# Gated cross-attention followed by a routed eight-expert feed-forward layer

A Trainium2 kernel in raw Bass, and a series of changes to it. Each change is traced through the code, then its result is given.

Each engine runs its own in-order program through the same 75 steps of `pipeline(step)`, and a tile of 128 token rows moves from stage to stage as the step number grows. `pe` does the projections, scores, value products and expert layers into PSUM, `act` and `dve` move and transform the results, `pool` does the rotary arithmetic and indirect DMAs, and `sp` issues the key loads and most of the weight loads. For 32 tiles the attention result is added into `x_all` and normalised, and each row is routed to an expert in five groups of tiles. From step `F0` = 33 the sorted rows pass through the experts' two layers, overlapping the last attention tiles. Buffers are rings of two to twenty slots, and only explicit semaphore counts order one engine against another.

## The inputs

The reference program's inputs, by name, type and shape:

~~~text
x: float32 [64, 64, 128]
ctx_1024: float32 [64, 64, 128]
mask_Bx1xS2_if1: int32 [64, 1, 64]
g_xattn: float32 [1]
g_ffn: float32 [1]
L0_xattn_Wq: float32 [128, 128]
L0_xattn_bq: float32 [128]
L0_xattn_Wk: float32 [128, 128]
L0_xattn_bk: float32 [128]
L0_xattn_Wv: float32 [128, 128]
L0_xattn_bv: float32 [128]
L0_xattn_Wo: float32 [128, 128]
L0_xattn_bo: float32 [128]
L0_ffn_W1: float32 [8, 128, 512]
L0_ffn_b1: float32 [8, 512]
L0_ffn_W2: float32 [8, 512, 128]
L0_ffn_b2: float32 [8, 128]
L0_ffn_Wr: float32 [128, 8]
L0_ffn_br: float32 [8]
~~~

## The kernel

This version passes the check below. Parts that the changes do not touch are left out, as marked.

~~~python
import math
from contextlib import ExitStack
import numpy as np
import concourse.bass as bass
from concourse import mybir
F32 = mybir.dt.float32
F16 = mybir.dt.float16
I32 = mybir.dt.int32
ALU = mybir.AluOpType
ACT = mybir.ActivationFunctionType
AX = mybir.AxisListType
PE_ENGINE, SP_ENGINE = mybir.EngineType.PE, mybir.EngineType.SP
P = 128
B, S, D = 64, 64, 128
H, HD = 16, 8
T = B * S // P
NE, FF = 8, 512
FC = FF // P
NS = T + NE - 1
NA = 4
STK = 32
ROW_MASK = 25
MASKED = -60000.0
SCALE = 1.0 / math.sqrt(HD)
EPS = 1e-5
OUT_OF_RANGE = 8192
RING = 4
VRING = 5
GOT = 20
W_SCALE = 64.0
QX = D + NE
ROW = 144
R_LOGIT, R_MEAN, R_VAR, R_STD, R_GATE, R_ID = 128, 136, 137, 138, 139, 140
CAP = 33 * P
SORTED = NE * CAP + P
GRP = 4
CHUNKS = ((0, 4), (4, 8), (8, 16), (16, 24), (24, 32))
GROUPS = ((0, 6), (6, 13), (13, 20), (20, 27), (27, 32))
EARLY = 2
SPLIT = GROUPS[EARLY][1]
N1 = math.ceil((SPLIT * P - NE * (P - 1)) / P)
N2 = NS - N1
PACK = 8
W1N, W2N = math.ceil(N1 / PACK), math.ceil(N2 / PACK)
F0 = SPLIT + 13
STEPS = F0 + NS + 3
FRING = 20
C_ID, C_COS, C_SIN, C_IOTA, C_REV, C_POW, C_EPS, C_OCT, NCF = 0, 128, 136, 144, 184, 192, 193, 194, 202
K_ID, K_TRI, K_ONE, K_EXP, K_SEL, K_BASE, NCH = 0, 128, 256, 384, 1408, 2432, 2440
def constants():
# ... lines 51 to 60 left out
    f[:, C_COS:C_COS + HD] = np.tile(c, (P // S, 1))
    f[:, C_SIN:C_SIN + HD] = np.tile(s, (P // S, 1))
# ... lines 63 to 81 left out
def wait(eng, sem, n):
    if n > 0:
        eng.wait_ge(sem, n)
def alone(eng, passed):
    eng.sem_inc(passed, 1)
def build(nc, x, ctx_t, mask, g_x, g_f, Wq, bq, Wk, bk, Wv, bv, Wo, bo, W1, W1r, W2, b2, Wr, br,
          x_t, WoN, const_f, const_h, const_i, rows, out):
    stack = ExitStack()
    with stack:
        def sb(name, shape, dt=F32):
            return stack.enter_context(nc.sbuf_tensor(name, shape, dt))
        def sem(name):
            return stack.enter_context(nc.semaphore(name))
# ... lines 95 to 152 left out
        WIN = 2 * H * STK + 8
# ... lines 154 to 203 left out
        ps = [stack.enter_context(nc.psum_tensor(f"ps{i}", [P, 1024], F32)) for i in range(4)]
# ... lines 205 to 260 left out
        def chunk_of(t):
            return next(c for c, (a, b) in enumerate(CHUNKS) if a <= t < b)
        def heads(a, first, n):
            return a[:, first:first + n * STK].rearrange("p (h r) -> p h r", r=STK)
        def q_stack(par):
            return heads(stk[:, par, :], 0, H)
        def k_stack(par):
            return heads(stk[:, par, :], H * STK + 8, H)
        def over_h(a, n):
            return a.rearrange("p (o d) -> p o d", o=1).broadcast_to([P, n, HD])
        def pipeline(step):
            for i in range(STEPS):
                step(i)
        def live(t):
            return 0 <= t < T
        def tile(u):
            return 0 <= u < NS
        def t_bank(u):
            return 6 if u < 4 else 6 + u % 2
        def y_bank(u):
            return 5 if u < 4 else (5, 0)[u % 2]
        def pair(u):
            return (u + N1 % 2) // 2
        def pair_count(u, ring):
            return 16 * sum(1 for v in range(NS) if pair(v) % ring == pair(u) % ring and pair(v) <= pair(u))
        def out_step(u):
            return F0 + 5 + u // 2 if u < 3 else min(max(SCATTER_AT) - 2 + u, STEPS - 1)
        def used(which, u):
            return max((v + 1 for v in range(u) if which(v) == which(u)), default=0)
        def sum_at(g):
            return (GROUPS[g][0] if g < len(GROUPS) else T) + g
        def oh_at(g):
            return slice(sum_at(g) + 1, sum_at(g + 1))
        GROUP_AT = {b - 1 + 5: g for g, (a, b) in enumerate(GROUPS)}
        STATS_AT = {i: (4 + 2 * i, 5 + 2 * i) if i < 4 else (i + 8,) for i in range(T - 8)}
        RSTD_AT = {1: 1, 3: 2, 7: 3, 11: 4, 15: 5, 19: 6, 23: 7}
        SCATTER_AT = {**{i: 1 for i in (*range(14, 20), *range(21, 30))}, 30: 2, 31: 2, 32: 1, 35: 3, 36: 2, 37: 2, 40: 3, 41: 2}
        EXPERT_AT = {4 + 3 * e: e for e in range(NE)}
# ... lines 299 to 323 left out
            def rows_of(c):
                a, b = CHUNKS[c]
                sp.dma_start(x_all[:, a:b, 0:D], x_d[:, a:b, :]).then_inc(s_x[c], 16)
# ... lines 327 to 332 left out
            def step(i):
                t = i - 1
                if live(t):
                    s, par = t % RING, t % 2
                    sp.wait_ge(kT_ev, t + 1)
                    alone(sp, sp_passed)
                    if t < RING:
                        sp.wait_ge(s_kz if t < 2 else s_kz2, 1)
                        alone(sp, sp_passed)
                    wait(sp, st_done, t - RING + 1)
                    alone(sp, sp_passed)
                    for g in range(4):
                        r = slice(STK * g, STK * g + STK)
                        sp.dma_start(kbd[r, s, g // 2, :, g % 2, :],
                                     kT[r, par, :, :].rearrange("p a (b k) -> p (a b) k", b=2)).then_inc(kbd_ld[s], 16)
                if i in (3, 9, 15):
                    columns_of(2 + (i - 3) // 6)
                if i in (5, 11, 17):
                    context_of(2 + (i - 5) // 6)
                if i in (6, 12):
                    rows_of(3 + (i - 6) // 6)
                if i == 2:
                    sp.dma_start(ids[:, :], const_i).then_inc(s_ids, 16)
                if i == 14:
                    sp.wait_ge(s_zb, 1)
                    alone(sp, sp_passed)
                    for r in (0, 32):
                        sp.dma_start(b2_f[r:r + NE, :], b2).then_inc(s_bld, 16)
                if i in EXPERT_AT:
                    e = EXPERT_AT[i]
                    wait(sp, s_w1lo, e - 1)
                    alone(sp, sp_passed)
                    sp.dma_start(w1_f[:, e % 2, :], W1[e, :, :]).then_inc(s_w1ld[e % 2], 16)
                    sp.dma_start(w1_r[:, e % 2, :], W1r[e, :, :]).then_inc(s_w1ld[e % 2], 16)
                if i - 1 in EXPERT_AT:
                    e = EXPERT_AT[i - 1]
                    sp.dma_start(w2_f[:, e, :, :], W2[e, :, :].rearrange("(c p) d -> p c d", p=P)).then_inc(s_w2ld, 16)
# ... lines 370 to 410 left out
        def _(pool):
            pool.memset(avg[:, :], 1.0 / P).then_inc(s_avg, 1)
            pool.memset(vx[:, :, :, :, :], 0.0).then_inc(s_vz, 1)
            pool.memset(kbd[:, 0:2, :, :, :, :], 0.0).then_inc(s_kz, 1)
            pool.wait_ge(s_cf, 16)
            def rstd_of(c):
# ... lines 417 to 429 left out
            def scatter():
# ... lines 431 to 435 left out
                pool.indirect_dma_start(
                    out=rows, out_offset=bass.IndirectOffsetOnAxis(ap=dest_i[:, t:t + 1], axis=0),
                    in_=x_all[:, t, :], in_offset=None,
                    bounds_check=SORTED - 1, oob_is_err=False).then_inc(g_sent[t >= SPLIT], 16)
                sent[0] += 1
            def step(i):
                t = i - 1
                if live(t):
                    par = t % 2
                    pool.wait_ge(hi_done, 2 * t + 2)
                    wait(pool, stk_done, t - 1)
                    f = rot[:, par, :].rearrange("p (h d) -> p h d", d=HD)
                    win = heads(stk[:, par, :], 0, 2 * H)
                    pool.tensor_tensor(win[:, :, 16:24], f, win[:, :, 8:16], ALU.subtract).then_inc(lo_done, 1)
                for _ in range(SCATTER_AT.get(i, 0)):
                    scatter()
                t = i
                if live(t):
                    par = t % 2
                    pool.wait_ge(qe_ev, t + 1)
                    pool.wait_ge(k_ev, t + 1)
                    wait(pool, hi_done, 2 * t - 2)
                    wait(pool, lo_done, t - 1)
                    f = qk[:, par, :].rearrange("p (h d) -> p h d", d=HD)
                    swapped = qk[:, par, :].rearrange("p (c two) -> p c two", two=2)[:, :, ::-1]
                    sin_p = sin_t.rearrange("p (o c two) -> p o c two", o=1, two=2).broadcast_to([P, 2 * H, HD // 2, 2])
                    pool.tensor_tensor(rot[:, par, :].rearrange("p (h d) -> p h d", d=HD), f, over_h(cos_t, 2 * H),
                                       ALU.mult).then_inc(rope1, 1)
                    pool.tensor_tensor(rot_s[:, par, :].rearrange("p (h c two) -> p h c two", c=HD // 2, two=2),
                                       qk[:, par, :].rearrange("p (h c two) -> p h c two", c=HD // 2, two=2)[:, :, :, ::-1],
                                       sin_p, ALU.mult).then_inc(rope2, 1)
                    pool.wait_ge(rope2, t + 1)
                    pool.tensor_tensor(rot[:, par, :], rot[:, par, :], rot_s[:, par, :], ALU.add).then_inc(rope_done, 1)
                if i in RSTD_AT:
                    rstd_of(RSTD_AT[i])
                if i in GROUP_AT:
                    rstd2_of(GROUP_AT[i])
                if i == 4:
                    pool.memset(blank[:, :], 0.0).then_inc(s_blank, 1)
                    pool.wait_ge(s_blank, 1)
                    pool.memset(blank_i[:, R_ID:R_ID + 1], OUT_OF_RANGE).then_inc(s_blank, 1)
                    pool.memset(x_all[:, :, R_ID:ROW], 0.0).then_inc(s_idc, 1)
                for u in range(NS):
                    if out_step(u) != i:
                        continue
                    pool.wait_ge(f_fin, u + 1)
                    alone(pool, pool_passed)
                    pool.indirect_dma_start(
                        out=out_d, out_offset=bass.IndirectOffsetOnAxis(ap=got_i[:, u % GOT, R_ID:R_ID + 1], axis=0),
                        in_=fin[:, u % FRING, :], in_offset=None,
                        bounds_check=B * S - 1, oob_is_err=False).then_inc(f_st[pair(u) % (FRING // 2)], 16)
            pipeline(step)
            for s in range(FRING // 2):
                pool.wait_ge(f_st[s], 16 * sum(1 for u in range(NS) if pair(u) % (FRING // 2) == s))
        @block.scalar
        def _(act):
            a, b = CHUNKS[0]
            act.dma_start(xt_all[:, a:b, :], xt_d[:, a:b, :]).then_inc(s_xt[0], 16)
            act.dma_start(ct_all[:, a:b, :], ct_d[:, a:b, :]).then_inc(s_xt[0], 16)
            act.dma_start(wkv[:, D:2 * D], Wv).then_inc(s_wkv, 16)
            act.dma_start(cf[:, :], const_f).then_inc(s_cf, 16)
            act.dma_start(ch[:, 0:K_EXP + P], const_h[:, 0:K_EXP + P]).then_inc(s_const, 16)
            a, b = CHUNKS[1]
            act.dma_start(xt_all[:, a:b, :], xt_d[:, a:b, :]).then_inc(s_xt[1], 16)
            act.dma_start(ct_all[:, a:b, :], ct_d[:, a:b, :]).then_inc(s_xt[1], 16)
            act.wait_ge(s_wkv, 32)
            act.activation(wkv[:, 0:D], wk_t[:, :], ACT.Copy, scale=W_SCALE).then_inc(s_ks, 1)
            def values(t, b):
                v_ps = ps_kv[:, D:2 * D].rearrange("p (j hh d) -> p j hh d", hh=2, d=HD)
                for hh in range(2):
                    act.activation(vx[64 * hh:64 * hh + 64, t % VRING, b, :, 16 * hh:16 * hh + HD],
                                   v_ps[64 * b:64 * b + 64, :, hh, :], ACT.Copy).then_inc(v_ev, 1)
            def step(i):
                t = i
                if live(t):
                    par = t % 2
                    act.wait_ge(qe_ev, t + 1)
                    act.activation(x_all[:, t, R_LOGIT:R_LOGIT + NE], ps_lx, ACT.Copy).then_inc(lx_ev, 1)
                    if t == 0:
                        act.wait_ge(s_mb, 2)
                    wait(act, rope2, t - 1)
                    act.activation(qk[:, par, D:2 * D], ps_kv[:, 0:D], ACT.Identity, scale=mask_s[:, t:t + 1]).then_inc(k_ev, 1)
                    if t == 0:
                        act.wait_ge(s_z1, 5)
                    wait(act, stk_done, t - 1)
                    act.activation(k_stack(par)[:, :, ROW_MASK], mask_b[:, t:t + 1].broadcast_to([P, H]), ACT.Copy
                                   ).then_inc(mrow, 1)
                    wait(act, pv_done, t - VRING + 1)
                    if t == 0:
                        act.wait_ge(s_v1, 2)
                    values(t, 0)
                t = i - 3
                if live(t):
                    act.wait_ge(mxT_done, t + 1)
                    wait(act, st_done, t - 1)
                    act.activation(mxT[:, t % 2, :], ps_mx, ACT.Copy).then_inc(mxT_ev, 1)
                t = i
                if live(t):
                    values(t, 1)
                if i == 1:
                    act.wait_ge(s_late, 48)
                    act.activation(tg[:, :], gates[:, :], ACT.Tanh).then_inc(s_tg, 1)
                t = i - 1
                if live(t):
                    act.wait_ge(stk_done, t + 1)
                    if t >= 2:
                        act.wait_ge(kbd_ld[(t - 2) % RING], ((t - 2) // RING + 1) * 64)
                    act.activation(kT[:, t % 2, :, :].rearrange("p a n -> p (a n)"), ps_stk[:, NA * P:2 * NA * P], ACT.Copy
                                   ).then_inc(kT_ev, 1)
                    wait(act, st_done, t - RING + 1)
                    act.activation(qT[:, t % RING, :, :].rearrange("p a n -> p (a n)"), ps_stk[:, 0:NA * P], ACT.Copy
                                   ).then_inc(qT_ev, 1)
                t = i - 3
                if live(t):
                    act.wait_ge(st_done, t + 1)
                    wait(act, pv_done, t - 1)
                    act.activation(pr[:, t % 2, :, :, :].rearrange("p j b q -> p (j b q)"), ps_st[:, :], ACT.Exp,
                                   scale=SCALE).then_inc(p_rdy, 1)
                if t == T - 1:
                    act.activation(warm[:, :], gates[:, :], ACT.Gelu)
                t = i - 4
                if live(t):
                    act.wait_ge(onT_done, t + 1)
                    wait(act, op_done, t - 1)
                    act.activation(onT[:, t % 2, :], ps_onT, ACT.Copy).then_inc(onT_ev, 1)
                u = i - F0
                if tile(u):
                    act.wait_ge(f_T, u + 1)
                    wait(act, f_h, u - 1)
                    act.activation(gT[:, u % 2, 0, :], bank[t_bank(u)][:, 0:P], ACT.Copy).then_inc(f_hi, 1)
                if i - 2 in EXPERT_AT:
                    e = EXPERT_AT[i - 2]
                    act.wait_ge(s_w1c, e + 1)
                    act.activation(w1_h[:, e, :], w1_f[:, e % 2, :], ACT.Copy, scale=W_SCALE).then_inc(s_w1hi, 1)
                if i - 2 in GROUP_AT:
                    g = GROUP_AT[i - 2]
                    a, b = GROUPS[g]
                    act.wait_ge(g_dif, g + 1)
                    act.activation(lexp[:, a:b, :], ldif[:, a:b, :], ACT.Exp).then_inc(g_exp, 1)
                u = i - F0 - 1
                if tile(u):
                    act.wait_ge(f_h, u + 1)
                    wait(act, f_y, u - 1)
                    act.activation(hT[:, u % 2, :, :].rearrange("p c n -> p (c n)"), bank[2 + u % 2], ACT.Gelu,
                                   scale=1.0 / W_SCALE).then_inc(f_gelu, 1)
            pipeline(step)
        @block.tensor
        def _(pe):
# ... lines 584 to 586 left out
            pe.matmul(bank[0][:, 0:D], avg[:, :], wq_t[:, :], start=True, stop=True)
            pe.matmul(bank[0][:, D:QX], avg[:, :], wr_n[:, :], start=True, stop=True).then_inc(s_means, 1)
            def rank_of(g):
                a, b = GROUPS[g]
                n = b - a
                pe.wait_ge(g_oh, g + 1)
                pe.wait_ge(g_sum, g + 1)
                wait(pe, g_read, g)
                o = ps_rank[:, 0:n * NE].rearrange("p (t e) -> p t e", e=NE)
                pe.matmul(o, tri_h, oh[:, oh_at(g), :], start=True, stop=False)
                for m in range(n - 1):
                    k = n - 1 - m
                    pe.matmul(o[:, m + 1:n, :], ones_h,
                              oh[:, sum_at(g) + 1 + m:sum_at(g) + 2 + m, :].broadcast_to([P, k, NE]), start=False, stop=False)
                mm = pe.matmul(o, ones_h, oh[:, sum_at(g):sum_at(g) + 1, :].broadcast_to([P, n, NE]), start=False, stop=True)
                if g in (EARLY, len(GROUPS) - 1):
                    mm = pe.matmul(ps_end, ones_h, oh[:, sum_at(g + 1), :], start=True, stop=True)
                mm.then_inc(g_rank, 1)
            experts, words = {}, {}
            def expert_numbers(u):
                if u in (0, N1):
                    a, b = (0, W1N) if u < N1 else (W1N, W1N + W2N)
                    pe.wait_ge(g_te, 1 if u < N1 else 2)
                    words.update(enumerate(nc.values_load_multi_w_load_instructions(
                        te_w[0:1, a:b], engines=[PE_ENGINE], min_val=0, max_val=8 ** PACK - 1,
                        skip_runtime_bounds_check_because="eight digits of 0 to 7, each a sum of seven comparisons")[1]))
                v = u if u < N1 else u - N1
                experts[u] = pe.snap((words[v // PACK] >> (3 * (v % PACK))) & 7)
            def rows_transposed(u):
                if u == 0:
                    pe.wait_ge(s_w1lo, NE)
                    pe.wait_ge(s_w2ld, 16 * NE)
                    pe.wait_ge(s_bh, 3)
                    pe.wait_ge(v_ev, 4 * T)
                if u == 5:
                    pe.wait_ge(on_done, T)
                pe.wait_ge(f_z, u + 1)
                if u < 6:
                    wait(pe, f_lo, used(t_bank, u))
                pe.transpose(bank[t_bank(u)][:, 0:P], z[:, u % 2, :], ident).then_inc(f_T, 1)
            def first_layer(u):
                e, par = experts[u], u % 2
                if u == 0:
                    pe.wait_ge(mx_done, T)
                pe.wait_ge(f_lo, u + 1)
                for c in range(FC):
                    o = bank[2 + par][:, P * c:P * c + P]
                    w_h = w1_h[:, bass.ds(e, 1), P * c:P * c + P].rearrange("p o n -> p (o n)")
                    w_l = w1_l[:, bass.ds(e, 1), P * c:P * c + P].rearrange("p o n -> p (o n)")
                    pe.matmul(o, w_h, gT[:, par, 0, :], start=True, stop=False)
                    pe.matmul(o, w_h, gT[:, par, 1, :], start=False, stop=False)
                    mm = pe.matmul(o, w_l, gT[:, par, 0, :], start=False, stop=True)
                mm.then_inc(f_h, 1)
            def second_layer(u):
                e, par = experts.pop(u), u % 2
                if u == 5:
                    pe.wait_ge(p_rdy, T)
                pe.wait_ge(f_gelu, u + 1)
                if u < 6 or u == NS - 1:
# ... lines 646 to 649 left out
                for c in range(FC):
                    mm = pe.matmul(o, hT[:, par, c, :], w2_f[:, bass.ds(e, 1), c, :].rearrange("p o n -> p (o n)"),
                                   start=False, stop=(c == FC - 1))
                mm.then_inc(f_y, 1)
            def step(i):
                t = i
                if live(t):
# ... lines 657 to 663 left out
                    if t == CHUNKS[c][0]:
                        pe.wait_ge(s_xt[c], 32)
                    wait(pe, v_ev, 4 * t)
                    wait(pe, lx_ev, t)
                    pe.matmul(ps_qx, xt_all[:, t, :], wqx[:, :], start=True, stop=True)
                    pe.matmul(ps_kv, ct_all[:, t, :], wkv[:, :], start=True, stop=False)
                    pe.matmul(ps_kv[:, 0:D], pick, bk_h[:, :], start=False, stop=True).then_inc(qkv_done, 1)
                t = i - 5
                if live(t):
                    pe.wait_ge(onT_ev, t + 1)
                if i - 3 in GROUP_AT:
                    if not live(t):
                        pe.wait_ge(x2_done, T)
                    rank_of(GROUP_AT[i - 3])
                if live(t):
                    pe.matmul(ps_op, pick, c_h[:, :], start=True, stop=False)
                    pe.matmul(ps_op, onT[:, t % 2, :], wo_x[:, :], start=False, stop=True).then_inc(op_done, 1)
                t = i - 4
                if live(t):
                    s, par = t % VRING, t % 2
                    pe.wait_ge(p_rdy, t + 1)
                    pe.wait_ge(v_ev, t * 4 + 4)
                    if t == 0:
                        pe.wait_ge(s_cs, 2)
                    wait(pe, on_done, t)
                    for j in range(8):
                        for b in range(2):
                            mm = pe.matmul(ps_o[S * b:S * b + S, 32 * j:32 * j + 32], pr[:, par, j, b, :], vx[:, s, b, j, :],
                                           start=True, stop=True)
                    mm.then_inc(pv_done, 1)
                if live(i - 5):
                    pe.wait_ge(x2_done, i - 4)
                if i - 3 in GROUP_AT and live(i - 5):
                    pe.wait_ge(g_read, GROUP_AT[i - 3] + 1)
                t = i - 3
                if live(t):
                    pe.wait_ge(mx_done, t + 1)
                    pe.transpose(ps_mx, mx[:, t % 2, :], ident_h).then_inc(mxT_done, 1)
                t = i - 1
                if live(t):
                    par = t % 2
                    pe.wait_ge(hi_done, 2 * t + 2)
                    pe.wait_ge(lo_done, t + 1)
                    pe.wait_ge(mrow, t + 1)
                    wait(pe, qT_ev, t)
                    for w in range(2):
                        first = w * (H * STK + 8)
                        for a in range(NA):
                            c = (w * NA + a) * P
                            mm = pe.transpose(ps_stk[:, c:c + P], stk[:, par, first + a * P:first + a * P + P], ident_h)
                    mm.then_inc(stk_done, 1)
                t = i - 3
                if live(t):
                    s, par = t % RING, t % 2
                    if t == 0:
                        pe.wait_ge(s_const2, 16)
                    pe.wait_ge(mxT_ev, t + 1)
                    wait(pe, p_rdy, t)
                    for j in range(8):
                        pe.matmul(ps_st[:, P * j:P * j + P], sel_h[:, j, :], mxT[:, par, :], start=True, stop=False)
                        for b in range(2):
                            c = P * j + S * b
                            mm = pe.matmul(ps_st[:, c:c + S],
                                           kbd[:, s, j % 2, 2 * (j // 2) + b, :, :].rearrange("p h k -> p (h k)"),
                                           qT[:, s, j // 2, S * b:S * b + S], start=False, stop=(b == 1))
                    mm.then_inc(st_done, 1)
                t = i - 4
                if live(t):
                    pe.wait_ge(on_done, t + 1)
                    pe.transpose(ps_onT, on[:, t % 2, :], ident).then_inc(onT_done, 1)
                t = i - 2
                if live(t):
                    s = t % RING
                    pe.wait_ge(kbd_ld[s], (t // RING) * 64 + 64)
                    pe.wait_ge(qT_ev, t + 1)
                    wait(pe, mx_done, t)
                    for a in range(NA):
                        for b in range(2):
                            mm = pe.matmul(ps_s[S * b:S * b + S, 2 * P * a:2 * P * a + 2 * P], qT[:, s, a, S * b:S * b + S],
                                           kbd[:, s, :, 2 * a + b, :, :].rearrange("p w h k -> p w (h k)"),
                                           start=True, stop=True)
                    mm.then_inc(s_done, 1)
                if i == 1:
                    pe.wait_ge(s_vo, 64)
                    pe.matmul(bank[7][:, 0:NE], wo_n[:, :], id_wr[:, P:QX], start=True, stop=True).then_inc(s_wox, 1)
                if i == 2:
                    pe.wait_ge(s_prep, 5)
                    pe.wait_ge(s_wow, 2)
                    pe.wait_ge(s_idw, 1)
                    pe.matmul(bank[7][:, P:P + QX], c_bc[:, :], id_wr[:, :], start=True, stop=True).then_inc(s_c, 1)
                if tile(i - F0):
                    rows_transposed(i - F0)
                if tile(i - F0 - 1):
                    first_layer(i - F0 - 1)
                if tile(i - F0):
                    expert_numbers(i - F0)
                if tile(i - F0 - 2):
                    second_layer(i - F0 - 2)
            pipeline(step)
        @block.vector
        def _(dve):
            dve.memset(bk_f[:, :], 0.0).then_inc(s_z0, 1)
            dve.memset(bk_h[:, :], 0.0).then_inc(s_z1, 1)
            dve.memset(stk[:, :, :], 0.0).then_inc(s_z1, 1)
            dve.wait_ge(s_z1, 2)
            for par in range(2):
                dve.memset(q_stack(par)[:, :, ROW_MASK:ROW_MASK + 1], 1.0).then_inc(s_z1, 1)
            dve.memset(mx[:, :, :], 0.0).then_inc(s_z1, 1)
            dve.memset(kbd[:, 2:RING, :, :, :, :], 0.0).then_inc(s_kz2, 1)
            dve.wait_ge(s_z1, 5)
            def stats_of(t):
                if t == CHUNKS[chunk_of(t)][0]:
                    dve.wait_ge(s_x[chunk_of(t)], 16)
                dve.bn_stats(st6[:, t % 2, :], x_all[:, t, 0:D]).then_inc(bn_s, 1)
                dve.wait_ge(bn_s, t + 1)
                dve.bn_aggr(mv[:, t, :], st6[:, t % 2, :]).then_inc(bn_a, 1)
                if t % GRP == GRP - 1:
                    dve.wait_ge(bn_a, t + 1)
                    ts = slice(t + 1 - GRP, t + 1)
                    dve.tensor_scalar(rvar[:, ts, :], mv[:, ts, 1:2], EPS, None, ALU.add).then_inc(rv1, 1)
            for t in range(GRP):
                stats_of(t)
            dve.wait_ge(s_vz, 1)
            for hh in range(2):
                dve.memset(vx[64 * hh:64 * hh + 64, :, :, :, 16 * hh + HD:16 * hh + HD + 1], 1.0).then_inc(s_v1, 1)
            dve.wait_ge(s_means, 1)
            dve.tensor_tensor(wqx[:, 0:D], wq_t[:, :], bank[0][:, 0:D], ALU.subtract).then_inc(s_wc, 1)
            dve.tensor_tensor(wqx[:, D:QX], wr_n[:, :], bank[0][:, D:QX], ALU.subtract).then_inc(s_wc, 1)
            dve.tensor_tensor(id_wr[:, P:QX], wr_n[:, :], bank[0][:, D:QX], ALU.subtract).then_inc(s_wc, 1)
            dve.wait_ge(s_kb, 32)
            up, low = slice(0, 64), slice(32, 64)
# ... lines 795 to 805 left out
            def output_bias():
                dve.wait_ge(s_cf, 16)
                dve.wait_ge(s_vo, 64)
                dve.tensor_copy(id_wr[:, 0:P], ident).then_inc(s_idw, 1)
                dve.tensor_tensor(c_tmp[:, :], wo_n[:, :], bv_bc[:, :], ALU.mult).then_inc(s_prep, 1)
                dve.wait_ge(s_prep, 1)
                dve.tensor_reduce(c_col[:, 0:1], c_tmp[:, :], AX.X, ALU.add).then_inc(s_prep, 1)
                dve.wait_ge(s_prep, 2)
                dve.tensor_scalar(c_col[:, 1:2], c_col[:, 0:1], bo_col[:, :], None, ALU.add).then_inc(s_prep, 1)
                dve.wait_ge(s_prep, 3)
                dve.wait_ge(s_tg, 1)
                dve.tensor_scalar(c_col[:, 2:3], c_col[:, 1:2], tg[:, 0:1], None, ALU.mult).then_inc(s_prep, 1)
                dve.wait_ge(s_prep, 4)
                dve.tensor_scalar(c_bc[:, :], ones_h, c_col[:, 2:3], None, ALU.mult).then_inc(s_prep, 1)
                dve.tensor_scalar(wo_x[:, 0:D], wo_t[:, :], tg[:, 0:1], None, ALU.mult).then_inc(s_wow, 1)
                dve.wait_ge(s_wox, 1)
                dve.tensor_scalar(wo_x[:, D:QX], bank[7][:, 0:NE], tg[:, 0:1], None, ALU.mult).then_inc(s_wow, 1)
            def output_bias_halves():
                dve.wait_ge(s_c, 1)
                dve.wait_ge(s_cz, 1)
                dve.tensor_copy(c_h[up, :], bank[7][up, P:P + QX]).then_inc(s_cs, 1)
                dve.wait_ge(s_cs, 1)
                dve.tensor_tensor(c_h[low, :], bank[7][low, P:P + QX], c_h[low, :], ALU.subtract).then_inc(s_cs, 1)
            def expert_biases():
                dve.wait_ge(s_bld, 32)
                dve.tensor_copy(b2_h[:, :], b2_f[:, :]).then_inc(s_bh, 1)
                dve.wait_ge(s_bh, 1)
                lo = slice(32, 32 + NE)
                dve.tensor_tensor(b2_h[lo, :], b2_f[lo, :], b2_h[lo, :], ALU.subtract).then_inc(s_bh, 1)
                dve.memset(z[:, :, D - 1:D], 1.0).then_inc(s_bh, 1)
# ... lines 836 to 840 left out
            def over_e(a, n):
                return a.rearrange("p (t o) -> p t o", o=1).broadcast_to([P, n, NE])
            def over_t(a, n):
                return a.rearrange("p (o e) -> p o e", o=1).broadcast_to([P, n, NE])
            def group(g):
                a, b = GROUPS[g]
                return slice(a, b), b - a
            def route_var(g):
                ts, n = group(g)
                dve.wait_ge(bn2_a, GROUPS[g][1])
                dve.tensor_scalar(rvar2[:, ts, :], x_all[:, ts, R_VAR:R_VAR + 1], EPS, None, ALU.add).then_inc(g_var, 1)
            def route_scaled(g):
                ts, n = group(g)
                dve.wait_ge(g_std, g + 1)
                dve.tensor_tensor(logit[:, ts, :], x_all[:, ts, R_LOGIT:R_LOGIT + NE],
                                  x_all[:, ts, R_STD:R_STD + 1].broadcast_to([P, n, NE]), ALU.mult).then_inc(r_logit, 1)
# ... lines 857 to 867 left out
            def route_dif(g):
                ts, n = group(g)
                dve.wait_ge(r_logit, 3 * g + 3)
                dve.tensor_tensor(ldif[:, ts, :], logit[:, ts, :], over_e(lmax[:, ts], n), ALU.subtract).then_inc(g_dif, 1)
# ... lines 872 to 885 left out
            def route_count(g):
                dve.wait_ge(g_oh, g + 1)
                wait(dve, g_sum, g)
                with nc.allow_low_precision(reason="whole numbers up to 33 * 8 + 32"):
                    dve.tensor_reduce(oh[:, sum_at(g + 1), :], oh[:, sum_at(g):sum_at(g + 1), :].rearrange("p t e -> p e t"),
                                      AX.X, ALU.add).then_inc(g_sum, 1)
            def route_place(g):
                ts, n = group(g)
                dve.wait_ge(g_rank, g + 1)
                if g in (EARLY, len(GROUPS) - 1):
                    k = int(g > EARLY)
                    dve.tensor_copy(end_f[:, k, :], ps_end).then_inc(g_end, 1)
                    if k == 1:
                        dve.tensor_copy(end_i[:, :], ps_end).then_inc(g_endi, 1)
                dve.tensor_tensor(place[:, ts, :], ps_rank[:, 0:n * NE].rearrange("p (t e) -> p t e", e=NE),
                                  oh[:, oh_at(g), :], ALU.mult).then_inc(g_read, 1)
# ... lines 902 to 939 left out
            def og(a, n):
                return a.rearrange("p (o n) -> p o n", o=1).broadcast_to([1, n, NE - 1])
# ... lines 942 to 952 left out
            def tile_offsets(k):
                n, ts, tc = table_span(k)
                then(dve.tensor_reduce(off_f[:, 0, ts], off_c[:, ts, :], AX.X, ALU.add))
                if k == 0:
                    dve.scalar_tensor_tensor(out=off_i[:, ts], in0=cf[0:1, C_IOTA:C_IOTA + n], scalar=float(P),
                                             in1=off_f[:, 0, ts], op0=ALU.mult, op1=ALU.add).then_inc(g_off, 1)
                else:
                    then(dve.tensor_tensor(off_f[:, 1, ts], first[:, ts], off_f[:, 0, ts], ALU.add))
# ... lines 961 to 976 left out
            def step(i):
                before, after, third = (GROUP_AT.get(i - n) for n in (1, 2, 3))
                u = i - F0
                if tile(u):
                    s = u % GOT
                    dve.wait_ge(f_got[pair(u) % (GOT // 2)], pair_count(u, GOT // 2))
                    wait(dve, f_T, u - 1)
                    dve.tensor_scalar(z[:, u % 2, 0:D - 1], got[:, s, 0:D - 1], got[:, s, R_MEAN:R_MEAN + 1],
                                      got[:, s, R_STD:R_STD + 1], ALU.subtract, ALU.mult).then_inc(f_z, 1)
                u = i - F0 - 1
                if tile(u):
                    dve.wait_ge(f_hi, u + 1)
                    wait(dve, f_h, u - 1)
                    dve.tensor_tensor(gT[:, u % 2, 1, :], bank[t_bank(u)][:, 0:P], gT[:, u % 2, 0, :], ALU.subtract
                                      ).then_inc(f_lo, 1)
                t = i
                if live(t):
# ... lines 994 to 998 left out
                    dve.scalar_tensor_tensor(out=qk[:, t % 2, 0:D], in0=ps_q, scalar=rstd[:, t, :], in1=bq_bc[:, :],
                                             op0=ALU.mult, op1=ALU.add).then_inc(qe_ev, 1)
                t = i - 5
                if live(t):
                    dve.wait_ge(op_done, t + 1)
                    dve.tensor_tensor(x_all[:, t, 0:QX], ps_op, x_all[:, t, 0:QX], ALU.add).then_inc(x2_done, 1)
                if third is not None:
                    route_place(third)
                t = i - 5
                if live(t):
                    dve.wait_ge(x2_done, t + 1)
                    dve.bn_stats(st6b[:, t % 2, :], x_all[:, t, 0:D]).then_inc(bn2_s, 1)
                    dve.wait_ge(bn2_s, t + 1)
                    dve.bn_aggr(x_all[:, t, R_MEAN:R_MEAN + 2], st6b[:, t % 2, :]).then_inc(bn2_a, 1)
                if i in GROUP_AT:
                    route_var(GROUP_AT[i])
                t = i - 4
                if live(t):
                    dve.wait_ge(pv_done, t + 1)
                    wait(dve, on_done, t - 1)
                    o_ps = ps_o.rearrange("p (h c) -> p h c", c=16)
                    dve.reciprocal(rden[:, t % 2, :], o_ps[:, :, HD]).then_inc(rden_done, 1)
                    dve.wait_ge(rden_done, t + 1)
                    wait(dve, onT_done, t - 1)
                    dve.tensor_tensor(on[:, t % 2, :].rearrange("p (h d) -> p h d", d=HD), o_ps[:, :, 0:HD],
                                      rden[:, t % 2, :].rearrange("p (h o) -> p h o", o=1).broadcast_to([P, H, HD]),
                                      ALU.mult).then_inc(on_done, 1)
                if i - 2 in EXPERT_AT:
                    e = EXPERT_AT[i - 2]
                    dve.wait_ge(s_w1ld[e % 2], 32 * (e // 2 + 1))
                    dve.tensor_tensor(w1_f[:, e % 2, :], w1_f[:, e % 2, :], w1_r[:, e % 2, :], ALU.subtract).then_inc(s_w1c, 1)
                if i - 3 in EXPERT_AT:
                    e = EXPERT_AT[i - 3]
                    dve.wait_ge(s_w1hi, e + 1)
                    dve.scalar_tensor_tensor(out=w1_l[:, e, :], in0=w1_f[:, e % 2, :], scalar=W_SCALE,
                                             in1=w1_h[:, e, :], op0=ALU.mult, op1=ALU.subtract).then_inc(s_w1lo, 1)
                if before is not None:
                    route_scaled(before)
                if after is not None:
                    route_cand(after)
                if third is not None:
                    route_sum(third)
                    route_dest(third)
                for t in STATS_AT.get(i, ()):
                    stats_of(t)
                if before is not None:
                    route_logits(before)
                if after is not None:
                    route_first(after)
                if third is not None:
                    route_recip(third)
                if before is not None:
                    route_max(before)
                if after is not None:
                    route_onehot(after)
                if third is not None:
                    route_gates(third)
                if before is not None:
                    route_dif(before)
                if after is not None:
                    route_count(after)
                t = i
                if live(t):
                    par = t % 2
                    dve.wait_ge(rope_done, t + 1)
                    wait(dve, stk_done, t - 1)
                    win = heads(stk[:, par, :], 0, 2 * H)
                    f = rot[:, par, :].rearrange("p (h d) -> p h d", d=HD)
                    q_f, k_f = (f[:, w * H:w * H + H, :].rearrange("p h (o d) -> p h o d", o=1).broadcast_to([P, H, 2, HD])
                                for w in range(2))
                    dve.tensor_copy(win[:, 0:H, 0:16].rearrange("p h (c d) -> p h c d", c=2), q_f).then_inc(hi_done, 1)
                    dve.tensor_copy(win[:, H:2 * H, :].rearrange("p h (c d) -> p h c d", c=4)[:, :, 1:4:2, :], k_f
                                    ).then_inc(hi_done, 1)
                t = i - 2
                if live(t):
                    dve.wait_ge(s_done, t + 1)
                    wait(dve, mxT_done, t - 1)
                    dve.tensor_reduce(mx[:, t % 2, 0:H], ps_s[:, :].rearrange("p (h k) -> p h k", k=S), AX.X, ALU.max
                                      ).then_inc(mx_done, 1)
                if i == 1:
                    dve.memset(c_h[:, :], 0.0).then_inc(s_cz, 1)
                    dve.memset(b2_f[:, :], 0.0).then_inc(s_zb, 1)
                    output_bias()
                if i == 2:
                    output_bias_halves()
                if i == 20:
                    expert_biases()
                if i == 8:
                    dve.wait_ge(s_ids, 16)
                    dve.wait_ge(s_idc, 1)
                    dve.tensor_copy(x_int[:, :, R_ID], ids[:, :]).then_inc(s_idc, 1)
                    dve.wait_ge(s_const2, 16)
                    dve.tensor_copy(oh[:, 0, :], base_h).then_inc(s_oh0, 1)
                    dve.memset(base[:, :, :, :], 0.0).then_inc(s_oh0, 1)
                    dve.memset(started[:, :], float(N1)).then_inc(s_oh0, 1)
                    then(dve.memset(te_c[:, :, :], 0.0))
# ... lines 1095 to 1115 left out
                if tile(u):
# ... lines 1117 to 1121 left out
                    dve.scalar_tensor_tensor(out=fin[:, s, :], in0=bank[y_bank(u)][:, 0:D],
                                             scalar=got[:, u % GOT, R_GATE:R_GATE + 1], in1=got[:, u % GOT, 0:D],
                                             op0=ALU.mult, op1=ALU.add).then_inc(f_fin, 1)
            pipeline(step)
_INS = ['x', 'ctx_1024', 'mask_Bx1xS2_if1', 'g_xattn', 'g_ffn', 'L0_xattn_Wq', 'L0_xattn_bq', 'L0_xattn_Wk',
        'L0_xattn_bk', 'L0_xattn_Wv', 'L0_xattn_bv', 'L0_xattn_Wo', 'L0_xattn_bo', 'W1_rows', 'W1_last_row',
        'L0_ffn_W2', 'L0_ffn_b2', 'L0_ffn_Wr', 'L0_ffn_br']
def kernel(**inputs):
# ... lines 1130 to 1143 left out
    for name in _INS + ["x_t", "WoN"] + list(tables):
        a = np.ascontiguousarray(laid[name] if name in laid else inputs[name])
        arrays[f"in_{name}"] = a
        args.append(nc.dram_tensor(f"in_{name}", a.shape, mybir.dt.from_np(a.dtype), kind="ExternalInput").ap())
    rows = nc.dram_tensor("rows", (SORTED, ROW), F32, kind="Internal").ap()
    out = nc.dram_tensor("out_0", (B, S, D), F32, kind="ExternalOutput").ap()
# ... lines 1150 to 1153 left out
~~~

## The check

Each version is built for the chip and then run in the instruction-level simulator with its race detector on. The run must end, and the outputs must be finite and agree with the reference within bounds. A version can fail by a data race (a PSUM bank conflict among them), a semaphore race, a deadlock, NaN or inf, wrong values, a read of memory that it has not written, or a refusal by the build. The simulator fills memory that was never written with NaN and refuses most reads of bytes that still belong to an earlier tile.

## Change 1, to the kernel above

~~~diff
--- before.py
+++ after.py
@@ -500,15 +500,28 @@
             act.dma_start(ct_all[:, a:b, :], ct_d[:, a:b, :]).then_inc(s_xt[1], 16)
             act.wait_ge(s_wkv, 32)
             act.activation(wkv[:, 0:D], wk_t[:, :], ACT.Copy, scale=W_SCALE).then_inc(s_ks, 1)
-            def values(t, b):
-                v_ps = ps_kv[:, D:2 * D].rearrange("p (j hh d) -> p j hh d", hh=2, d=HD)
-                for hh in range(2):
-                    act.activation(vx[64 * hh:64 * hh + 64, t % VRING, b, :, 16 * hh:16 * hh + HD],
-                                   v_ps[64 * b:64 * b + 64, :, hh, :], ACT.Copy).then_inc(v_ev, 1)
             def step(i):
+                t = i - 4
+                if live(t):
+                    act.wait_ge(st_done, t + 1)
+                    wait(act, pv_done, t - 1)
+                    act.activation(pr[:, t % 2, :, :, :].rearrange("p j b q -> p (j b q)"), ps_st[:, :], ACT.Exp,
+                                   scale=SCALE).then_inc(p_rdy, 1)
+                if t == T - 1:
+                    act.activation(warm[:, :], gates[:, :], ACT.Gelu)
+                t = i - 3
+                if live(t):
+                    act.wait_ge(mxT_done, t + 1)
+                    wait(act, st_done, t - 1)
+                    act.activation(mxT[:, t % 2, :], ps_mx, ACT.Copy).then_inc(mxT_ev, 1)
+                u = i - F0
+                if tile(u):
+                    act.wait_ge(f_T, u + 1)
+                    wait(act, f_h, u - 1)
+                    act.activation(gT[:, u % 2, 0, :], bank[t_bank(u)][:, 0:P], ACT.Copy).then_inc(f_hi, 1)
                 t = i
                 if live(t):
-                    par = t % 2
+                    par, s = t % 2, t % RING
                     act.wait_ge(qe_ev, t + 1)
                     act.activation(x_all[:, t, R_LOGIT:R_LOGIT + NE], ps_lx, ACT.Copy).then_inc(lx_ev, 1)
                     if t == 0:
@@ -520,19 +533,7 @@
                     wait(act, stk_done, t - 1)
                     act.activation(k_stack(par)[:, :, ROW_MASK], mask_b[:, t:t + 1].broadcast_to([P, H]), ACT.Copy
                                    ).then_inc(mrow, 1)
-                    wait(act, pv_done, t - VRING + 1)
-                    if t == 0:
-                        act.wait_ge(s_v1, 2)
-                    values(t, 0)
-                t = i - 3
-                if live(t):
-                    act.wait_ge(mxT_done, t + 1)
-                    wait(act, st_done, t - 1)
-                    act.activation(mxT[:, t % 2, :], ps_mx, ACT.Copy).then_inc(mxT_ev, 1)
-                t = i
-                if live(t):
-                    values(t, 1)
-                if i == 1:
+                if i == 3:
                     act.wait_ge(s_late, 48)
                     act.activation(tg[:, :], gates[:, :], ACT.Tanh).then_inc(s_tg, 1)
                 t = i - 1
@@ -545,15 +546,18 @@
                     wait(act, st_done, t - RING + 1)
                     act.activation(qT[:, t % RING, :, :].rearrange("p a n -> p (a n)"), ps_stk[:, 0:NA * P], ACT.Copy
                                    ).then_inc(qT_ev, 1)
-                t = i - 3
-                if live(t):
-                    act.wait_ge(st_done, t + 1)
-                    wait(act, pv_done, t - 1)
-                    act.activation(pr[:, t % 2, :, :, :].rearrange("p j b q -> p (j b q)"), ps_st[:, :], ACT.Exp,
-                                   scale=SCALE).then_inc(p_rdy, 1)
-                if t == T - 1:
-                    act.activation(warm[:, :], gates[:, :], ACT.Gelu)
-                t = i - 4
+                t = i
+                if live(t):
+                    s = t % RING
+                    wait(act, pv_done, t - RING + 1)
+                    if t == 0:
+                        act.wait_ge(s_v1, 2)
+                    v_ps = ps_kv[:, D:2 * D].rearrange("p (j hh d) -> p j hh d", hh=2, d=HD)
+                    for b in range(2):
+                        for hh in range(2):
+                            act.activation(vx[64 * hh:64 * hh + 64, s, b, :, 16 * hh:16 * hh + HD],
+                                           v_ps[64 * b:64 * b + 64, :, hh, :], ACT.Copy).then_inc(v_ev, 1)
+                t = i - 5
                 if live(t):
                     act.wait_ge(onT_done, t + 1)
                     wait(act, op_done, t - 1)
~~~

The change reorders the scalar engine's step: `Exp` and the `onT` copy run one step later, `Tanh` moves to step 3, and `vx` is written near the end, indexed by `t % RING`. Two things are to be checked: whether `s_tg` is raised without needing `dve` work that follows `output_bias`, and whether `act` and `pe` use the same `vx` slot for each tile.

`ACT.Tanh` with `.then_inc(s_tg, 1)` stands under `if i == 3`, behind `act.wait_ge(qe_ev, t + 1)` of steps 0, 1 and 2, which ask for 1, 2 and 3. `dve` raises `qe_ev` once per step, so it stands at 2 when `dve` ends step 1 in `output_bias()` and meets `dve.wait_ge(s_tg, 1)`. The third increment belongs to `dve` step 2, behind that wait. `act` is held in step 2 with `qe_ev` at 2 of 3, and `dve` in step 1 with `s_tg` at 0 of 1. Both streams are in order, so neither moves. `pe` stops in step 2 at `pe.wait_ge(s_prep, 5)`: three raises precede the `s_tg` wait and two follow it.

`act` writes `vx` at `t % RING`, with `RING` 4, while `pe` reads at `t % VRING`, with `VRING` 5. Tile 4 is written to slot 0 and read from slot 4, which holds only `pool`'s zeros and `dve`'s ones. That second fault gives wrong values, but `pe` reads tile 4 at step 8, and the circle has closed by step 2.

Verdict: it deadlocks.

Result: the version deadlocked.

~~~text
DeadlockException: Deadlock detected!
simulate(): machine quiescent with 21 timeline(s) still parked — deadlock:
  core 0 I-1640: parked on SemWait { wait: SyncWait { sync_type: semaphore, id: 164, ant_name: Some("q_scaled"), wait_mode: sem_ge_imm, wait_value: Some(3), wait_reg: None }, receive_overhead_ns: 8 }
  core 0 I-1642: parked on DeviceAcquire { device: Engine { engine: Activation, component: WAIT_STAGE }, role: OTHER, parts: DeviceParts { mask: 65535, mode: 0 } }
  core 0 I-1644: parked on DeviceAcquire { device: Engine { engine: Activation, component: WAIT_STAGE }, role: OTHER, parts: DeviceParts { mask: 65535, mode: 0 } }
  core 0 I-1646: parked on DeviceAcquire { device: Engine { engine: Activation, component: WAIT_STAGE }, role: OTHER, parts: DeviceParts { mask: 65535, mode: 0 } }
[cut]
~~~

## Change 2, to the kernel above

~~~diff
--- before.py
+++ after.py
@@ -676,6 +676,8 @@
                         pe.wait_ge(x2_done, T)
                     rank_of(GROUP_AT[i - 3])
                 if live(t):
+                    if t == 0:
+                        pe.wait_ge(s_cs, 2)
                     pe.matmul(ps_op, pick, c_h[:, :], start=True, stop=False)
                     pe.matmul(ps_op, onT[:, t % 2, :], wo_x[:, :], start=False, stop=True).then_inc(op_done, 1)
                 t = i - 4
@@ -693,7 +695,7 @@
                     mm.then_inc(pv_done, 1)
                 if live(i - 5):
                     pe.wait_ge(x2_done, i - 4)
-                if i - 3 in GROUP_AT and live(i - 5):
+                if i - 3 in GROUP_AT:
                     pe.wait_ge(g_read, GROUP_AT[i - 3] + 1)
                 t = i - 3
                 if live(t):
~~~

The change adds a first-tile wait on `s_cs` before the `ps_op` matmuls and drops the `live(i - 5)` condition from the tensor engine's `g_read` wait. Two things are to be checked: whether `dve` can raise `g_read` for the last group without needing `pe` work that follows the new wait, and whether `s_cs` reaches 2 without needing `pe` work from step 5 onward.

`GROUP_AT[36]` is 4 and `live(34)` is false, so the dropped condition adds one wait: `pe` step 39 asks `g_read` for 5. The next `pe` work is `rows_transposed(6)`, which itself waits `f_z` for 7 from the top of `dve` step 39. The new wait therefore adds only the `dve` instructions between that `z` and `route_place(4)`. The `gT` subtraction for u = 5 needs `f_hi` at 6 and `f_h` at 4. `act`'s copy follows `f_T` at 6 from `pe` step 38, and `first_layer(3)` is in step 37. The blocks for t = 39 and t = 34 are not live. `route_place` needs `g_rank` at 5, which `rank_of(4)` raises ahead of the wait in step 39. Its multiply then brings `g_read` to 5 with no later `pe` work.

`output_bias_halves` raises `s_cs` twice in `dve` step 2, after `s_c` from `pe` step 2 and `s_cz` from `dve` step 1. `pe` already passes `pe.wait_ge(s_cs, 2)` in step 4, in the `ps_o` block at t = 0. The same count in step 5 cannot hold it.

Verdict: it passes the check.

Result: the version passed the check.

## Change 3, to the kernel above

~~~diff
--- before.py
+++ after.py
@@ -1032,6 +1032,21 @@
                     dve.wait_ge(s_w1hi, e + 1)
                     dve.scalar_tensor_tensor(out=w1_l[:, e, :], in0=w1_f[:, e % 2, :], scalar=W_SCALE,
                                              in1=w1_h[:, e, :], op0=ALU.mult, op1=ALU.subtract).then_inc(s_w1lo, 1)
+                t = i - 6
+                if live(t):
+                    dve.wait_ge(op_done, t + 1)
+                    dve.wait_ge(lx_ev, t + 1)
+                    dve.tensor_tensor(x_all[:, t, 0:QX], ps_op, x_all[:, t, 0:QX], ALU.add).then_inc(x2_done, 1)
+                if third is not None:
+                    route_place(third)
+                t = i - 6
+                if live(t):
+                    dve.wait_ge(x2_done, t + 1)
+                    dve.bn_stats(st6b[:, t % 2, :], x_all[:, t, 0:D]).then_inc(bn2_s, 1)
+                    dve.wait_ge(bn2_s, t + 1)
+                    dve.bn_aggr(x_all[:, t, R_MEAN:R_MEAN + 2], st6b[:, t % 2, :]).then_inc(bn2_a, 1)
+                if i in GROUP_AT:
+                    route_var(GROUP_AT[i])
                 if before is not None:
                     route_scaled(before)
                 if after is not None:
@@ -1057,6 +1072,13 @@
                     route_dif(before)
                 if after is not None:
                     route_count(after)
+                t = i - 2
+                if live(t):
+                    dve.wait_ge(s_done, t + 1)
+                    wait(dve, mxT_done, t - 1)
+                    dve.tensor_reduce(mx[:, t % 2, :].rearrange("p (w h) -> p w h", w=2)[:, :, 0:8],
+                                      ps_s[:, :].rearrange("p (w h k) -> p w h k", w=2, k=S), AX.X, ALU.max
+                                      ).then_inc(mx_done, 1)
                 t = i
                 if live(t):
                     par = t % 2
@@ -1069,17 +1091,11 @@
                     dve.tensor_copy(win[:, 0:H, 0:16].rearrange("p h (c d) -> p h c d", c=2), q_f).then_inc(hi_done, 1)
                     dve.tensor_copy(win[:, H:2 * H, :].rearrange("p h (c d) -> p h c d", c=4)[:, :, 1:4:2, :], k_f
                                     ).then_inc(hi_done, 1)
-                t = i - 2
-                if live(t):
-                    dve.wait_ge(s_done, t + 1)
-                    wait(dve, mxT_done, t - 1)
-                    dve.tensor_reduce(mx[:, t % 2, 0:H], ps_s[:, :].rearrange("p (h k) -> p h k", k=S), AX.X, ALU.max
-                                      ).then_inc(mx_done, 1)
-                if i == 1:
+                if i == 3:
                     dve.memset(c_h[:, :], 0.0).then_inc(s_cz, 1)
                     dve.memset(b2_f[:, :], 0.0).then_inc(s_zb, 1)
                     output_bias()
-                if i == 2:
+                if i == 4:
                     output_bias_halves()
                 if i == 20:
                     expert_biases()
~~~

The change adds an `i - 6` block of residual update, `route_place`, statistics and `route_var`, moves the `mx` reduction earlier with split columns, and moves `output_bias` and `output_bias_halves` to steps 3 and 4. Two things are to be checked: whether each tile's `ps_op` is added to `x_all` exactly once, and whether `s_prep` reaches 5 without needing `pe` work that follows its step-2 wait.

The `i - 5` block stays and still adds `ps_op` to `x_all[:, t, 0:QX]`, and the new `i - 6` block adds it again. In step 6 the first block has waited `op_done` for 2, so `ps_op` no longer holds tile 0's projection when the second adds it to tile 0. Each tile is summed twice. That fault begins at step 6.

The five raises of `s_prep` are all in `output_bias()`, now at the end of `dve` step 3. `pe` step 2 ends its attention work with `qkv_done` at 3 and `s_done` at 1, then meets `pe.wait_ge(s_prep, 5)` with `s_prep` at 0. `dve` step 3 opens with the `in0=ps_q` read for t = 3, whose matmuls, and the fourth `qkv_done`, are in `pe` step 3. Further down, still ahead of `if i == 3`, `dve.wait_ge(s_done, t + 1)` for t = 1 asks for 2, also raised in `pe` step 3. So `dve` needs `pe` to leave step 2, and `pe` leaves step 2 only after `dve` has finished step 3's tail. The circle closes before step 6.

Verdict: it deadlocks.

Result: the version deadlocked.

~~~text
DeadlockException: Deadlock detected!
simulate(): machine quiescent with 13 timeline(s) still parked — deadlock:
  Core 0: DVE waits for PE, PE waits for DVE.
  Core 0: DVE is stuck at I-8596 (EventSemaphore, just before kernel.py:999): projected (Sem163) is 3 and must be >= 4. PE I-2726 (Matmult, kernel.py:670) would add 1, but comes 5 instructions after I-2720, where PE is stuck; 28 more instructions would add to it.
  Core 0: PE is stuck at I-2720 (EventSemaphore, just before kernel.py:753): setup_steps (Sem139) is 0 and must be >= 5. DVE I-8617 (TensorTensor, kernel.py:810) would add 1, but comes 15 instructions after I-8596, where DVE is stuck; 4 more instructions would 
~~~
